# A change to a kernel

A Trainium2 kernel in Tile. Each change is traced through the code before it is run; then its result is given, and at the end why.

## The inputs

From the reference program:

~~~python
kernel_name = 'mk_seq_preln_d1_jaxref_r8_f7b0b5'
_drawn_inputs = setup_inputs
def setup_inputs(seed: int=0):
    np.random.seed(seed)
    _w = jnp.asarray
    def _L0_attn_setup():
        import jax, jax.numpy as jnp
        import numpy as np
        import math
        DIM, NHEAD, WINDOW = (128, 16, 128)
        DK = DIM // NHEAD
        key = jax.random.key(seed)
        k1, k2, k3 = jax.random.split(key, 3)
        x = jax.random.normal(k1, (4, 256, DIM), dtype=jnp.float32)
        w_qkv = jax.random.normal(k2, (3 * DIM, DIM), dtype=jnp.float32) * (1.0 / math.sqrt(DIM))
        w_proj = jax.random.normal(k3, (DIM, DIM), dtype=jnp.float32) * (1.0 / math.sqrt(DIM))
        return {'x': x, 'w_qkv': w_qkv, 'w_proj': w_proj}
    _L0_attn_in = _L0_attn_setup()
    def _L0_ffn_setup():
        import jax, jax.numpy as jnp
        import numpy as np
        TOPK = 8
        BN_EPS = 1e-05
        key = jax.random.key(seed)
        ks = jax.random.split(key, 5)
        b, n, d = (2, 128, 128)
        h, nk, kd = (8, 32, 128)
        ne = nk * nk
        scale = 0.02
        return {'inputs': jax.random.normal(ks[0], (b, n, d), jnp.float32), 'gamma': jnp.ones((d,), jnp.float32), 'beta': jnp.zeros((d,), jnp.float32), 'w_q': jax.random.normal(ks[1], (2 * h * kd, d), jnp.float32) * scale, 'keys': jax.random.normal(ks[2], (h, nk, 2, kd), jnp.float32) * scale, 'key_in': jax.random.normal(ks[3], (ne, d), jnp.float32) * scale, 'key_out': jax.random.normal(ks[4], (ne, d), jnp.float32) * scale}
    _L0_ffn_in = _L0_ffn_setup()
    _d = {'L0_attn_x': _L0_attn_in['x'], 'L0_attn_w_qkv': _L0_attn_in['w_qkv'], 'L0_attn_w_proj': _L0_attn_in['w_proj'], 'L0_ffn_gamma': _L0_ffn_in['gamma'], 'L0_ffn_beta': _L0_ffn_in['beta'], 'L0_ffn_w_q': _L0_ffn_in['w_q'], 'L0_ffn_keys': _L0_ffn_in['keys'], 'L0_ffn_key_in': _L0_ffn_in['key_in'], 'L0_ffn_key_out': _L0_ffn_in['key_out']}
    _x0 = _d['L0_attn_x']
    _d['L0_attn_x'] = jax.random.normal(jax.random.fold_in(jax.random.key(seed), 1), (16, 512, 128), dtype=_x0.dtype)
    del _x0
    return _d
def setup_inputs(seed=0):
    import zlib
    import numpy as np
    out = dict(_drawn_inputs(seed))
    spreads = {'L0_ffn_gamma': (1.0, 0.6), 'L0_ffn_beta': (0.0, 0.8)}
    factors = {'L0_ffn_w_q': 8.0, 'L0_ffn_keys': 8.0, 'L0_ffn_key_in': 8.0, 'L0_ffn_key_out': 8.0}
    for name, (base, spread) in spreads.items():
        noise = np.random.default_rng([zlib.crc32(name.encode()), seed]).standard_normal(out[name].shape)
        drawn = base * np.exp(spread * noise) if base else spread * noise
        out[name] = jnp.asarray(drawn.astype(out[name].dtype))
    for name, factor in factors.items():
        out[name] = (out[name] * factor).astype(out[name].dtype)
    return out
~~~

## The kernel

This version passes the check below.

~~~python
import math
from contextlib import ExitStack
from itertools import chain
import concourse.bass as bass
import concourse.tile as tile
from concourse import mybir
from concourse._compat import with_exitstack
from concourse.masks import make_identity
F32 = mybir.dt.float32
BF16 = mybir.dt.bfloat16
I32 = mybir.dt.int32
U32 = mybir.dt.uint32
U8 = mybir.dt.uint8
AF = mybir.ActivationFunctionType
ALU = mybir.AluOpType
AX = mybir.AxisListType
PSUM = bass.MemoryType.PSUM
P = 128
EPS = 1e-5
MASKED = 1e9
HIGHEST = 3.4028234663852886e38
LOWEST = -HIGHEST
def bc(ap, axis, n):
    ap = ap.unsqueeze(axis)
    shape = list(ap.shape)
    shape[axis] = n
    return ap.to_broadcast(shape)
def together(*steps):
    steps = list(steps)
    while steps:
        steps = [s for s in steps if next(s, steps) is not steps]
@with_exitstack
def kernel_body(
    ctx: ExitStack,
    tc: tile.TileContext,
    x: bass.AP,
    w_qkv: bass.AP,
    w_proj: bass.AP,
    gamma: bass.AP,
    beta: bass.AP,
    w_q: bass.AP,
    keys: bass.AP,
    key_in: bass.AP,
    key_out: bass.AP,
    out: bass.AP,
):
    nc = tc.nc
    B, T, D = x.shape
    NH = 16
    DK = D // NH
    NQ = T // P
    NG = NH // 4
    H, NK = keys.shape[0], keys.shape[1]
    NE = NK * NK
    NBLK = NE // P
    TOPK = 8
    CH = 4
    NCH = B // CH
    const = ctx.enter_context(tc.tile_pool(name="const", bufs=1))
    keep = ctx.enter_context(tc.tile_pool(name="keep", bufs=1))
    w_qkv_sb = const.tile([P, 3, D], F32, name="w_qkv_sb")
    nc.scalar.dma_start(w_qkv_sb, w_qkv.rearrange("(c o) d -> o c d", o=P))
    w_proj_sb = const.tile([P, D], F32, name="w_proj_sb")
    nc.scalar.dma_start(w_proj_sb, w_proj)
    xs = []
    for b in range(B):
        t = keep.tile([P, NQ, D], F32, name=f"x_{b}")
        nc.sync.dma_start(t, x[b].rearrange("(t p) d -> p t d", p=P))
        xs.append(t)
    ahead = ctx.enter_context(tc.tile_pool(name="ahead", bufs=2))
    gb = const.tile([P, 2], F32, name="gb")
    nc.scalar.dma_start(gb[:, 0:1], gamma.unsqueeze(1))
    nc.scalar.dma_start(gb[:, 1:2], beta.unsqueeze(1))
    NP, NC = P // 2, NE // (P // 2)
    key_out_sb = const.tile([P, NC, D], F32, name="key_out_sb")
    ident = const.tile([P, P], F32, name="ident")
    make_identity(nc, ident)
    ident_bf = const.tile([P, P], BF16, name="ident_bf")
    nc.vector.tensor_copy(ident_bf, ident)
    eps = const.tile([P, 1], F32, name="eps")
    nc.gpsimd.memset(eps, EPS)
    one = const.tile([P, 1], F32, name="one")
    nc.gpsimd.memset(one, 1.0)
    band_f = const.tile([P, 3, P], F32, name="band_f")
    nc.gpsimd.memset(band_f, 0.0)
    for i, sign in ((0, 1), (2, -1)):
        nc.gpsimd.affine_select(
            out=band_f[:, i], in_=band_f[:, i], compare_op=ALU.is_ge, fill=-MASKED,
            base=0, pattern=[[sign, P]], channel_multiplier=-sign,
        )
    band = const.tile([P, 3, P], BF16, name="band")
    nc.vector.tensor_copy(band, band_f)
    def counted(shape, pattern, dtype, name, base=0):
        t_i = const.tile([P] + shape, I32, name=f"{name}_i")
        nc.gpsimd.iota(t_i, pattern=pattern, base=base, channel_multiplier=0)
        if dtype == I32:
            return t_i
        t = const.tile([P] + shape, dtype, name=name)
        nc.vector.tensor_copy(t, t_i)
        return t
    nums_p = counted([NP], [[NC, NP]], F32, "nums_p")
    nums_c = counted([NC], [[1, NC]], F32, "nums_c")
    less_nums = const.tile([P, NP], BF16, name="less_nums")
    nc.vector.tensor_scalar_mul(less_nums, nums_p, -1.0)
    wqT = const.tile([P, D], F32, name="wqT")
    wkT = const.tile([P, D], F32, name="wkT")
    wvT = const.tile([P, D], F32, name="wvT")
    wprojT = const.tile([P, D], F32, name="wprojT")
    key_inT = const.tile([P, NC, NP], F32, name="key_inT")
    wsim = const.tile([P, H * 2 * NK], F32, name="wsim")
    xts = {}
    def load(b):
        xts[b] = ahead.tile([P, T], F32, tag="xt", name=f"xt_{b}")
        nc.sync.dma_start(xts[b], xT[b])
    far = ctx.enter_context(tc.tile_pool(name="far", bufs=1, space=bass.MemoryType.DRAM))
    xT = [far.tile([P, T], F32, name=f"xT_{b}") for b in range(B)]
    bn_st = keep.tile([P, B, 6], F32, name="bn_st")
    out_v = out.rearrange("b (t p) d -> b p t d", p=P)
    with ExitStack() as at:
        ln = at.enter_context(tc.tile_pool(name="ln", bufs=2))
        fix = at.enter_context(tc.tile_pool(name="fix", bufs=1))
        w2 = at.enter_context(tc.tile_pool(name="w2", bufs=2))
        w3 = at.enter_context(tc.tile_pool(name="w3", bufs=3))
        dr = at.enter_context(tc.tile_pool(name="dr", bufs=2, space=bass.MemoryType.DRAM))
        ps_s = at.enter_context(tc.tile_pool(name="ps_s", bufs=3, space=PSUM))
        ps_e = at.enter_context(tc.tile_pool(name="ps_e", bufs=3, space=PSUM))
        ps_o = at.enter_context(tc.tile_pool(name="ps_o", bufs=1, space=PSUM))
        ps_m = at.enter_context(tc.tile_pool(name="ps_m", bufs=1, space=PSUM))
        pw = at.enter_context(tc.tile_pool(name="pw", bufs=2))
        def mm(*args, **kw):
            tc.keep_in_program_order(nc.tensor.matmul(*args, **kw))
        def tr(out, in_, eye):
            tc.keep_in_program_order(nc.tensor.transpose(out, in_, eye))
        wt_ps = ps_e.tile([P, T], F32, tag="e", name="wt_ps")
        for c in range(3):
            tr(wt_ps[:, c * P : (c + 1) * P], w_qkv_sb[:, c], ident)
        tr(wt_ps[:, 3 * P :], w_proj_sb, ident)
        for c, w in enumerate((wqT, wkT, wvT, wprojT)):
            nc.vector.tensor_copy(w, wt_ps[:, c * P : (c + 1) * P])
        def weights_of_experts():
            for v in range(2):
                nc.sync.dma_start(
                    key_out_sb[v * NP : v * NP + NP], key_out.rearrange("(p c) d -> p c d", c=NC)
                )
            loads = [
                (f"key_in_{i}", key_in[4 * P * i : 4 * P * i + 4 * P].rearrange("(c p) d -> p c d", p=P))
                for i in range(2)
            ]
            loads.append(("keys", keys.rearrange("(c a) k p d -> (a k) c (p d)", c=2)))
            loads += [
                (f"w_q_{i}", w_q[4 * P * i : 4 * P * i + 4 * P].rearrange("(c k) d -> k c d", k=P))
                for i in range(4)
            ]
            raw = {}
            def fetch(i):
                if i < len(loads):
                    name, src = loads[i]
                    raw[i] = pw.tile([P, 4, D], F32, tag="raw", name=name)
                    dst = raw[i]
                    if name == "keys":
                        dst = dst.rearrange("q (c p) d -> q c (p d)", p=2)
                    nc.sync.dma_start(dst, src)
            fetch(0)
            fetch(1)
            yield
            yield
            yield
            keysT = fix.tile([P, 2, 2, P], F32, name="keysT")
            for i in range(len(loads)):
                w = raw.pop(i)
                ps = ps_m.tile([P, 4, P], F32, tag="m", name=f"prep_ps_{i}")
                if i < 3:
                    for c in range(4):
                        tr(ps[:, c], w[:, c], ident)
                else:
                    for c in range(4):
                        s, h = divmod(4 * (i - 3) + c, H)
                        mm(
                            ps[:, c, 0:NK], lhsT=w[:, c],
                            rhs=keysT[:, h // 4, s, (h % 4) * NK : (h % 4 + 1) * NK],
                            start=True, stop=True,
                        )
                if i < 2:
                    nc.scalar.copy(
                        key_inT[:, :, NP // 2 * i : NP // 2 * i + NP // 2],
                        ps.rearrange("d k (p c) -> d c (k p)", c=NC),
                    )
                elif i == 2:
                    nc.scalar.copy(keysT.rearrange("p c s k -> p (c s) k"), ps)
                else:
                    s, h = divmod(4 * (i - 3), H)
                    nc.scalar.copy(
                        wsim.rearrange("p (h s k) -> p h s k", s=2, k=NK)[:, h : h + 4, s],
                        ps[:, :, 0:NK],
                    )
                fetch(i + 2)
                yield
                yield
        VW = 32
        vaug = [fix.tile([P, NQ, NH, VW], F32, name=f"vaug_{i}") for i in range(3)]
        NR = 96
        zeros = fix.tile([P, T], BF16, name="zeros")
        nc.gpsimd.memset(zeros, 0.0)
        masked = fix.tile([P, 3 * P], BF16, name="masked")
        NU, NBUF = B * NG, 6
        qst = [fix.tile([P, 4, T], BF16, name=f"qst_{i}") for i in range(NBUF)]
        kst = [fix.tile([P, 4, T], BF16, name=f"kst_{i}") for i in range(NBUF)]
        def clear(i):
            nc.gpsimd.memset(qst[i].bitcast(F32), 0.0)
            nc.gpsimd.memset(kst[i].bitcast(I32), 0x3F803F80)
        clear(0)
        clear(1)
        pieced, attns, norms = {}, {}, {}
        tops, probs, outs = {}, {}, {}
        def ln_stats(bs, name, into):
            n = len(bs) * NQ
            mv = ln.tile([P, CH * NQ, 2], F32, tag=f"mv{name}", name=f"mv{name}_{bs[0]}", bufs=3)
            for i in range(n):
                st = ln.tile([P, 6], F32, tag="st", name=f"st{name}_{bs[0]}_{i}", bufs=4)
                nc.vector.bn_stats(st, xs[bs[i // NQ]][:, i % NQ])
                nc.vector.bn_aggr(mv[:, i], st)
                if i % NQ == NQ - 1:
                    yield
            rstd = ln.tile([P, CH * NQ], F32, tag=f"rs{name}", name=f"rs{name}_{bs[0]}", bufs=3)
            nc.scalar.activation(rstd[:, 0:n], mv[:, 0:n, 1], AF.Sqrt, bias=eps)
            nc.vector.reciprocal(rstd[:, 0:n], rstd[:, 0:n])
            for i, b in enumerate(bs):
                into[b] = mv[:, i * NQ : i * NQ + NQ], rstd[:, i * NQ : i * NQ + NQ]
            yield
        def normalised_T(b, mv, rstd, dst, tag):
            xn = w2.tile([P, NQ, D], F32, tag="xn", name=f"{tag}_{b}")
            for t in range(NQ):
                nc.gpsimd.tensor_scalar(
                    xn[:, t], xs[b][:, t], mv[:, t, 0:1], rstd[:, t : t + 1],
                    ALU.subtract, ALU.mult,
                )
                if t % 2:
                    yield
            ps = ps_m.tile([P, NQ, P], F32, tag="m", name=f"{tag}_ps_{b}")
            for t in range(NQ):
                tr(ps[:, t], xn[:, t], ident)
            nc.scalar.copy(dst, ps.rearrange("p t q -> p (t q)"))
            yield
        def pieces(full, dst, n):
            rest = w2.tile([P, T], F32, tag="rest", name=f"rest_{n}")
            nc.gpsimd.tensor_copy(dst[:, 0], full)
            yield
            nc.gpsimd.tensor_tensor(rest, full, dst[:, 0], ALU.subtract)
            yield
            nc.gpsimd.tensor_copy(dst[:, 1], rest)
            yield
            nc.gpsimd.tensor_tensor(dst[:, 2], rest, dst[:, 1], ALU.subtract)
            yield
        def prepare(b):
            xnT = w2.tile([P, T], F32, tag="xnT", name=f"xnT_{b}")
            yield from normalised_T(b, *norms.pop(b), xnT, "xn")
            for what, w in (("q", wqT), ("k", wkT)):
                ps = ps_m.tile([P, T], F32, tag="m", name=f"{what}_ps_{b}")
                mm(ps, lhsT=w, rhs=xnT, start=True, stop=True)
                full = w2.tile([P, T], F32, tag="full", name=f"{what}f_{b}")
                nc.scalar.mul(full, ps, 1.0 / math.sqrt(DK) if what == "q" else 1.0)
                yield
                pc = w2.tile([P, 3, T], BF16, tag="pc", name=f"{what}p_{b}")
                yield from pieces(full, pc, f"{what}_{b}")
                via = dr.tile([3, P, T], BF16, tag=f"{what}v", name=f"{what}v_{b}")
                nc.sync.dma_start(via.rearrange("s c t -> c s t"), pc)
                pieced[what, b] = via
            va = vaug[b % 3]
            if b < 3:
                nc.gpsimd.memset(va, 0.0)
                nc.gpsimd.memset(va[:, :, :, DK : DK + 1], 1.0)
            v_ps = ps_m.tile([P, NQ, NH, DK], F32, tag="m", name=f"v_ps_{b}")
            for t in range(NQ):
                mm(
                    v_ps[:, t].rearrange("p h k -> p (h k)"),
                    lhsT=xnT[:, t * P : (t + 1) * P], rhs=wvT, start=True, stop=True,
                )
            nc.scalar.copy(va[:, :, :, 0:DK], v_ps)
            yield
        def lay(n):
            b, g = divmod(n, NG)
            if 2 <= n < NBUF:
                clear(n)
            for what, st in (("q", qst[n % NBUF]), ("k", kst[n % NBUF])):
                src = pieced[what, b].rearrange("s (h d) t -> s d h t", d=DK)
                for i in range(3):
                    for j in range(3):
                        r = (3 * i + j) * DK
                        nc.sync.dma_start(
                            st[r : r + DK], src[i if what == "q" else j, :, 4 * g : 4 * g + 4]
                        )
            nc.sync.dma_start(qst[n % NBUF][NR : NR + 3], bc(zeros[0:3], 1, 4))
        def near(t):
            return [u for u in (t - 1, t, t + 1) if 0 <= u < NQ]
        def greatest(n, t):
            q, k = qst[n % NBUF], kst[n % NBUF]
            if t == 0:
                tops[n] = w2.tile([P, NQ, 4], F32, tag="mx", name=f"mx_{n}")
            us = near(t)
            k0, w = us[0] * P, len(us) * P
            from_u = P if t == 0 else 0
            for h in range(4):
                s_ps = ps_s.tile([P, 3, P], F32, tag="s", name=f"s_ps_{n}_{t}_{h}")
                s = s_ps.rearrange("p u k -> p (u k)")[:, 0:w]
                mm(
                    s, lhsT=q[:, h, t * P : (t + 1) * P], rhs=k[:, h, k0 : k0 + w],
                    start=True, stop=True,
                )
                nc.vector.tensor_tensor_reduce(
                    masked[:, 0:w], s, band.rearrange("p u k -> p (u k)")[:, from_u : from_u + w],
                    1.0, LOWEST, ALU.add, ALU.max, tops[n][:, t, h : h + 1],
                )
                yield
        def greatest_pieces(n):
            top = tops.pop(n)
            mp = w2.tile([P, NQ, 3, 4], BF16, tag="mp", name=f"mp_{n}")
            rest = w2.tile([P, NQ, 4], F32, tag="mr", name=f"mr_{n}")
            nc.gpsimd.tensor_scalar_mul(rest, top, -1.0)
            nc.gpsimd.tensor_copy(mp[:, :, 0], rest)
            nc.gpsimd.tensor_tensor(rest, rest, mp[:, :, 0], ALU.subtract)
            nc.gpsimd.tensor_copy(mp[:, :, 1], rest)
            nc.gpsimd.tensor_tensor(mp[:, :, 2], rest, mp[:, :, 1], ALU.subtract)
            tops[n] = mp
        def greatest_rows(n):
            mp = tops.pop(n)
            mT_ps = ps_m.tile([12, NQ, P], BF16, tag="m", name=f"mT_ps_{n}")
            for t in range(NQ):
                tr(mT_ps[:, t], mp[:, t].rearrange("p s h -> p (s h)"), ident_bf)
            mT = w2.tile([12, T], BF16, tag="mT", name=f"mT_{n}")
            nc.scalar.copy(mT, mT_ps.rearrange("r t q -> r (t q)"))
            for i in range(3):
                nc.sync.dma_start(qst[n % NBUF][NR + i : NR + i + 1], mT[4 * i : 4 * i + 4])
        def exponentials(n, u):
            q, k = qst[n % NBUF], kst[n % NBUF]
            ts = near(u)
            q0, w = ts[0] * P, len(ts) * P
            pT = w3.tile([P, 4, 3 * P], F32, tag="pT", name=f"pT_{n}_{u}")
            for h in range(4):
                e_ps = ps_e.tile([P, T], F32, tag="e", name=f"e_ps_{n}_{u}_{h}")
                mm(
                    e_ps[:, 0:w], lhsT=k[:, h, u * P : (u + 1) * P], rhs=q[:, h, q0 : q0 + w],
                    start=True, stop=True,
                )
                nc.scalar.activation(pT[:, h, 0:w], e_ps[:, 0:w], AF.Exp)
                if h % 2:
                    yield
            for t in ts:
                if t != u:
                    side = pT[:, :, (t - ts[0]) * P : (t - ts[0] + 1) * P]
                    sign = 1 if t < u else -1
                    nc.gpsimd.affine_select(
                        out=side, in_=side, compare_op=ALU.is_ge, fill=0.0, base=0,
                        pattern=[[0, 4], [sign, P]], channel_multiplier=-sign,
                    )
            probs[n, u] = pT
        def weigh(n, u):
            b, g = divmod(n, NG)
            ts = near(u)
            q0, w = ts[0] * P, len(ts) * P
            pT = probs.pop((n, u))
            if u == 0:
                outs[n] = ps_o.tile([P, T], F32, tag="o", name=f"o_ps_{n}")
            for j in range(4):
                mm(
                    outs[n][32 * j : 32 * j + 32, q0 : q0 + w], lhsT=vaug[b % 3][:, u, 4 * g + j],
                    rhs=pT[:, j, 0:w], start=u == 0, stop=u == NQ - 1, skip_group_check=True,
                )
            if u == NQ - 1:
                oT = w2.tile([P, T], F32, tag="oT", name=f"oT_{n}")
                nc.scalar.copy(oT, outs[n])
                outs[n] = oT
        def divide(n):
            b, g = divmod(n, NG)
            oT = outs.pop(n)
            if g == 0:
                attns[b] = w2.tile([P, NQ, NH, DK], F32, tag="attn", name=f"attn_{b}")
            t_ps = ps_m.tile([P, NQ, 4, VW], F32, tag="m", name=f"t_ps_{n}")
            for t in range(NQ):
                tr(t_ps[:, t].rearrange("p j k -> p (j k)"), oT[:, t * P : (t + 1) * P], ident)
            rec = w2.tile([P, NQ, 4], F32, tag="rec", name=f"rec_{n}")
            nc.vector.reciprocal(rec, t_ps[:, :, :, DK])
            nc.vector.tensor_tensor(
                attns[b][:, :, 4 * g : 4 * g + 4], t_ps[:, :, :, 0:DK], bc(rec, 3, DK), ALU.mult
            )
        def project(b):
            attn = attns.pop(b)
            a_ps = ps_m.tile([P, NQ, P], F32, tag="m", name=f"a_ps_{b}")
            for t in range(NQ):
                tr(a_ps[:, t], attn[:, t].rearrange("p h k -> p (h k)"), ident)
            aT = w2.tile([P, T], F32, tag="aT", name=f"aT_{b}")
            nc.scalar.copy(aT, a_ps.rearrange("p t q -> p (t q)"))
            yield
            y_ps = ps_m.tile([P, NQ, D], F32, tag="m", name=f"y_ps_{b}")
            for t in range(NQ):
                mm(y_ps[:, t], lhsT=aT[:, t * P : (t + 1) * P], rhs=wprojT, start=True, stop=True)
            nc.vector.tensor_add(xs[b], y_ps, xs[b])
        def second_norm(bs):
            into = {}
            yield from ln_stats(bs, "b", into)
            for b in bs:
                t = w2.tile([P, T], F32, tag="xiT", name=f"xiT_{b}")
                yield from normalised_T(b, *into[b], t, "xi")
                nc.vector.bn_stats(bn_st[:, b], t)
                nc.sync.dma_start(xT[b], t)
        AHEAD, LAID, LATE = 2, 4, 2
        for _ in ln_stats([0], "a", norms):
            pass
        preparing, beside, ending = iter(()), iter(()), iter(())
        for s in range(-2 * NG * NQ, (NU + 1) * NQ):
            n, u = divmod(s, NQ)
            b, g = divmod(n, NG)
            if g == u == 0 and b + 2 < B:
                preparing = prepare(b + 2)
            if g == u == 0 and b == -2:
                beside = chain(ln_stats([1], "a", norms), ln_stats([2, 3], "a", norms))
            if g == 2 and u == 0 and b == 0:
                beside = chain(beside, weights_of_experts())
            if u == 0 and g == 1 and b >= 0 and b % CH == 1 and b // CH + 1 < NCH:
                c = b // CH + 1
                beside = chain(beside, ln_stats(range(c * CH, c * CH + CH), "a", norms))
            if u == 0 and g == 2 and b % CH == 0 and b >= CH:
                beside = chain(beside, second_norm(range(b - CH, b)))
            if u == 0 and g == 1 and b == B - 1:
                beside = chain(beside, second_norm(range(B - CH, B - 1)))
                load(0)
                load(1)
            tops_of = greatest(n + AHEAD, u) if 0 <= n + AHEAD < NU else iter(())
            probs_of = exponentials(n, u) if 0 <= n < NU else iter(())
            next(tops_of, None)
            next(probs_of, None)
            next(tops_of, None)
            if 0 <= s - LATE < NU * NQ:
                weigh(*divmod(s - LATE, NQ))
            together(tops_of, probs_of)
            if u == 0 and 0 <= n + AHEAD - 1 < NU:
                greatest_pieces(n + AHEAD - 1)
            if u == 1 and 0 <= n + AHEAD - 1 < NU:
                greatest_rows(n + AHEAD - 1)
            if u == 2 and 0 <= n - 1 < NU:
                divide(n - 1)
                if n % NG == 0:
                    ending = project(n // NG - 1)
            elif u != 1:
                next(ending, None)
            next(preparing, None)
            if g == NG - 1 and u == NQ - 1:
                for _ in preparing:
                    pass
            next(beside, None)
            if u == NQ - 1 and 0 <= n + LAID < NU:
                lay(n + LAID)
        for _ in ending:
            pass
        for _ in chain(beside, second_norm([B - 1])):
            pass
    bn_mv = const.tile([P, 2], F32, name="bn_mv")
    nc.vector.bn_aggr(bn_mv, bn_st.rearrange("p b s -> p (b s)"))
    bn_a = const.tile([P, 1], F32, name="bn_a")
    nc.scalar.activation(bn_a, bn_mv[:, 1:2], AF.Sqrt, bias=eps)
    nc.vector.reciprocal(bn_a, bn_a)
    nc.vector.tensor_mul(bn_a, bn_a, gb[:, 0:1])
    b2 = ctx.enter_context(tc.tile_pool(name="b2", bufs=2))
    fix = ctx.enter_context(tc.tile_pool(name="fix_cols", bufs=1))
    ps_w = ctx.enter_context(tc.tile_pool(name="ps_w", bufs=2, space=PSUM))
    ps_u = ctx.enter_context(tc.tile_pool(name="ps_u", bufs=1, space=PSUM))
    ps_x = ctx.enter_context(tc.tile_pool(name="ps_x", bufs=3, space=PSUM))
    ps_t = ctx.enter_context(tc.tile_pool(name="ps_t", bufs=1, space=PSUM))
    HK = H * TOPK
    HT, QT = P // 2, P // 4
    NM = QT // 2
    HM = NM // 2
    halves = [slice(v * HT, v * HT + HT) for v in range(2)]
    class InOrder:
        def __init__(self, engine):
            self.engine = engine
        def __getattr__(self, name):
            op = getattr(self.engine, name)
            return lambda *args, **kw: tc.keep_in_program_order(op(*args, **kw))
    pe, dve, act, pool = (InOrder(e) for e in (nc.tensor, nc.vector, nc.scalar, nc.gpsimd))
    cols = []
    for m in range(2):
        col = fix.tile([P, 2, NM, 2, NC], F32, name=f"cols_{m}")
        pool.memset(col, 0.0)
        cols.append(col)
    xbs, downs, gels, gs, ups, outs_T = {}, {}, {}, {}, {}, {}
    sims, tops, cands, idxs, bytes_of, steps_of = {}, {}, {}, {}, {}, {}
    bests, ws, shares, places, shifts, words, nums, turned = {}, {}, {}, {}, {}, {}, {}, {}
    mines, rows, weights = {}, {}, {}
    def scale(b):
        xb = b2.tile([P, T], F32, tag="xb", name=f"xb_{b}")
        dve.tensor_scalar(xb, xts[b], bn_mv[:, 0:1], bn_a, ALU.subtract, ALU.mult)
        act.activation(xb, xb, AF.Identity, bias=gb[:, 1:2])
        xbs[b] = xb
    def down(b, k):
        if k == 0:
            gels[b] = b2.tile([P, NC, NQ, 2, QT], F32, tag="gel", name=f"gel_{b}")
        xt_v = xts[b].rearrange("d (t s v n) -> d v t s n", s=2, v=2, n=QT)
        d_ps = ps_x.tile([P, 2, NQ, 2, QT], F32, tag="x", name=f"dn_ps_{b}_{k}")
        for i in range(2):
            for v in range(2):
                pe.matmul(
                    d_ps[halves[v], i], lhsT=key_inT[:, 2 * k + i], rhs=xt_v[:, v],
                    start=i == 0, stop=i == 1, skip_group_check=True,
                )
        downs[b, k] = d_ps
    def gelu(b, k):
        act.activation(gels[b][:, 2 * k : 2 * k + 2], downs.pop((b, k)), AF.Gelu)
    def score(j):
        b, t = divmod(j, NQ)
        sims[j] = ps_x.tile([P, 2 * H, NK], F32, tag="x", name=f"sim_ps_{j}")
        pe.matmul(
            sims[j].rearrange("p c k -> p (c k)"), lhsT=xbs[b][:, t * P : (t + 1) * P], rhs=wsim,
            start=True, stop=True,
        )
    def take_scores(j):
        sim = b2.tile([P, 2 * H, NK], F32, tag="sim", name=f"sim_{j}")
        act.copy(sim, sims[j])
        sims[j] = sim
    def best_keys(j):
        top = b2.tile([P, H, 2, TOPK], F32, tag="top", name=f"top_{j}")
        tops[j] = top
        for c in range(2 * H):
            dve.max(top[:, c // 2, c % 2], sims[j][:, c])
            if c == 3:
                yield
    def sums_of_keys(j):
        cand = b2.tile([P, H, TOPK, TOPK], F32, tag="cand", name=f"cand_{j}")
        top = tops[j]
        pool.tensor_tensor(cand, bc(top[:, :, 0], 3, TOPK), bc(top[:, :, 1], 2, TOPK), ALU.add)
        cands[j] = cand
    def where_keys(j):
        idx = b2.tile([P, H, 2, TOPK], U32, tag="idx", name=f"idx_{j}")
        sim, top = sims.pop(j), tops.pop(j)
        for c in range(2 * H):
            dve.max_index(idx[:, c // 2, c % 2], top[:, c // 2, c % 2], sim[:, c])
        idxs[j] = idx
    def pack_keys(j):
        packed = b2.tile([P, H, 2, TOPK], U8, tag="packed", name=f"packed_{j}")
        act.copy(packed, idxs.pop(j))
        words_of = packed.rearrange("p h s k -> p (h s k)").bitcast(I32)
        words_of = words_of.rearrange("p (h s u) -> p s h u", h=H, s=2)
        step = b2.tile([P, 2, H], I32, tag="step", name=f"step_{j}")
        pool.tensor_tensor(step, words_of[:, :, :, 1], words_of[:, :, :, 0], ALU.subtract)
        bytes_of[j], steps_of[j] = words_of, step
    def best_sums(j):
        best = b2.tile([P, H, TOPK], F32, tag="best", name=f"best_{j}")
        for h in range(H):
            dve.max(best[:, h], cands[j][:, h].rearrange("p a b -> p (a b)"))
        bests[j] = best
    def less_greatest(j):
        w = b2.tile([P, H, TOPK], F32, tag="w", name=f"w_{j}")
        pool.tensor_tensor(w, bests[j], bc(bests[j][:, :, 0], 2, TOPK), ALU.subtract)
        act.activation(w, w, AF.Exp)
        ws[j] = w
    def where_sums(j):
        place = b2.tile([P, H, TOPK], U32, tag="place", name=f"place_{j}")
        best, cand = bests.pop(j), cands.pop(j)
        for h in range(H):
            dve.max_index(place[:, h], best[:, h], cand[:, h].rearrange("p a b -> p (a b)"))
        place = place.rearrange("p h k -> p (h k)")
        upper = b2.tile([P, 2, HK], U32, tag="upper", name=f"upper_{j}")
        shift = b2.tile([P, 2, HK], U32, tag="shift", name=f"shift_{j}")
        for i, right in enumerate((5, 2)):
            dve.tensor_scalar(
                upper[:, i], place, right, 1, ALU.logical_shift_right, ALU.bitwise_and
            )
        places[j], shifts[j] = upper, shift
        for i, left in enumerate((0, 3)):
            dve.tensor_scalar(
                shift[:, i], place, left, 24, ALU.logical_shift_left, ALU.bitwise_and
            )
    def pick_words(j):
        upper = places.pop(j).bitcast(I32).rearrange("p s (h k) -> p s h k", h=H)
        word = b2.tile([P, 2, H, TOPK], I32, tag="word", name=f"word_{j}")
        pool.tensor_tensor(word, upper, bc(steps_of.pop(j), 3, TOPK), ALU.mult)
        pool.tensor_tensor(word, word, bc(bytes_of.pop(j)[:, :, :, 0], 3, TOPK), ALU.add)
        words[j] = word
    def share_of(j):
        w = ws.pop(j)
        zs = b2.tile([P, H], F32, tag="zs", name=f"zs_{j}")
        dve.tensor_reduce(zs, w, AX.X, ALU.add)
        dve.reciprocal(zs, zs)
        share = b2.tile([P, H, TOPK], F32, tag="share", name=f"share_{j}")
        pool.tensor_tensor(share, w, bc(zs, 2, TOPK), ALU.mult)
        shares[j] = share
    def numbers(j):
        key = words.pop(j).rearrange("p s h k -> p s (h k)").bitcast(U32)
        dve.tensor_tensor(key, key, shifts.pop(j), ALU.logical_shift_right)
        num = b2.tile([P, 3, HK], U32, tag="num", name=f"num_{j}")
        dve.tensor_scalar(num[:, 0], key[:, 0], NK - 1, 5, ALU.bitwise_and, ALU.logical_shift_left)
        dve.tensor_scalar(num[:, 1], key[:, 1], NC, None, ALU.bitwise_and)
        dve.tensor_scalar(num[:, 2], key[:, 1], NC - 1, None, ALU.bitwise_and)
        nums[j] = num
    def turn(j):
        num = b2.tile([P, 3, HK], BF16, tag="num_bf", name=f"num_bf_{j}")
        act.copy(num, nums.pop(j))
        x_ps = ps_t.tile([P, 3, HT], F32, tag="t", name=f"x_ps_{j}")
        share = shares.pop(j).rearrange("p h k -> p (h k)")
        for i, (to, what, eye) in enumerate((
            (2, share, ident), (0, num[:, 0], ident_bf), (0, num[:, 1], ident_bf),
            (1, num[:, 2], ident_bf),
        )):
            for v in range(2):
                pe.matmul(
                    x_ps[halves[v], to], lhsT=what, rhs=eye[:, halves[v]],
                    start=i == 0, stop=i != 1, skip_group_check=True,
                )
        p_bf = b2.tile([P, HT], BF16, tag="p_bf", name=f"p_bf_{j}")
        act.copy(p_bf, x_ps[:, 0])
        wT = b2.tile([P, HT], F32, tag="wT", name=f"wT_{j}")
        act.copy(wT, x_ps[:, 2])
        turned[j] = x_ps, p_bf, wT
    def some(t, m, rows_of=slice(0, P)):
        return t.rearrange("p (v m n) -> p m v n", v=2, m=2)[rows_of, m]
    def ones_of_c(j):
        mine = b2.tile([P, 2, 2, NM, NC], BF16, tag="mine", name=f"mine_{j}")
        dve.tensor_tensor(
            mine.rearrange("p v m n c -> p (v m n) c"), bc(turned[j][0][:, 1], 2, NC),
            bc(nums_c, 1, HT), ALU.is_equal,
        )
        mines[j] = mine
    def weights_at_c(j, m):
        for s in range(2):
            pool.tensor_tensor(
                cols[m][halves[s], :, :, s], mines[j][halves[s], :, m],
                bc(some(turned[j][2], m, halves[s]), 3, NC), ALU.mult,
            )
    def ones_of_p(j, m):
        dve.tensor_tensor(
            rows[j, m][:, 0], bc(some(turned[j][0][:, 0], m)[:, 0], 2, NP), bc(nums_p, 1, NM),
            ALU.is_equal,
        )
    def other_ones_of_p(j, m):
        rows[j, m] = b2.tile([P, 2, NM, NP], F32, tag="row", name=f"row_{j}_{m}")
        for n in range(0, NM, HM):
            off_ps = ps_x.tile([P, HM, NP], F32, tag="x", name=f"off_ps_{j}_{m}_{n}")
            for start, rhs in (
                (True, bc(some(turned[j][1], m)[:, 1, n : n + HM], 2, NP)),
                (False, bc(less_nums, 1, HM)),
            ):
                pe.matmul(off_ps, lhsT=ident_bf, rhs=rhs, start=start, stop=not start)
            off_p = b2.tile([P, HM, NP], BF16, tag="off_p", name=f"off_p_{j}_{m}_{n}")
            act.activation(off_p, off_ps, AF.Square)
            act.activation(rows[j, m][:, 1, n : n + HM], off_p, AF.Relu, bias=one, scale=-1.0)
    def weigh(j, m):
        row, col = rows.pop((j, m)), cols[m]
        w_ps = ps_w.tile([P, NM, 2 * NC], F32, tag="w", name=f"w_ps_{j}_{m}")
        for n in range(NM):
            for v in range(2):
                pe.matmul(
                    w_ps[halves[v], n], lhsT=row[:, v, n],
                    rhs=col[:, v, n].rearrange("p s c -> p (s c)"),
                    start=n == 0, stop=True, skip_group_check=True,
                )
        weights[j, m] = w_ps
    def take_weights(j, m):
        b, t = divmod(j, NQ)
        if t == m == 0:
            gs[b] = b2.tile([P, NC, NQ, 2, QT], F32, tag="g", name=f"g_{b}")
        g = gs[b][:, :, t, :, m * NM : m * NM + NM]
        act.copy(g, weights.pop((j, m)).rearrange("p n (s c) -> p c s n", s=2))
    def weigh_experts(j, m):
        b, t = divmod(j, NQ)
        g = gs[b][:, :, t, :, m * NM : m * NM + NM]
        pool.tensor_tensor(g, g, gels[b][:, :, t, :, m * NM : m * NM + NM], ALU.mult)
    def up(b, cs):
        if 0 in cs:
            ups[b] = ps_u.tile([P, 2, 512], F32, tag="u", name=f"up_ps_{b}")
        for c in cs:
            for v in range(2):
                pe.matmul(
                    ups[b][:, v, 0 : T // 2], lhsT=key_out_sb[halves[v], c],
                    rhs=gs[b][halves[v], c].rearrange("p t s n -> p (t s n)"),
                    start=c == 0, stop=c == NC - 1,
                )
        if NC - 1 in cs:
            oT = b2.tile([P, 2 * NQ, 2, QT], F32, tag="oT", name=f"oT_{b}")
            act.copy(oT, ups.pop(b)[:, :, 0 : T // 2].rearrange("d v (t n) -> d t v n", n=QT))
            outs_T[b] = oT
    def finish(b):
        oT = outs_T.pop(b)
        o_ps = ps_x.tile([P, NQ, D], F32, tag="x", name=f"o_ps_{b}")
        for t in range(NQ):
            pe.transpose(
                o_ps[:, t], oT[:, 2 * t : 2 * t + 2].rearrange("d s v n -> d (s v n)"), ident
            )
        outs_T[b] = o_ps
    def store(b):
        o_sb = b2.tile([P, NQ, D], F32, tag="o_sb", name=f"o_sb_{b}")
        dve.tensor_add(o_sb, outs_T.pop(b), xs[b])
        nc.sync.dma_start(out_v[b], o_sb)
    NB = B * NQ
    scale(0)
    score(0)
    take_scores(0)
    for _ in best_keys(0):
        pass
    sums_of_keys(0)
    for k in range(3):
        down(0, k)
        gelu(0, k)
    def fill(i, place):
        b, t = divmod(i, NQ)
        k = 2 * (t - 1)
        if t % 2:
            if b + 1 == B:
                return
            if place == 0:
                for n in range(3):
                    down(b + 1, k + n)
                gelu(b + 1, k)
                gelu(b + 1, k + 1)
            else:
                down(b + 1, k + 3)
                gelu(b + 1, k + 2)
                gelu(b + 1, k + 3)
        elif t == 0:
            if b > 1:
                up(b - 2, range(8, 14) if place == 0 else range(14, NC))
        elif b > 0:
            up(b - 1, range(6) if place == 0 else range(6, 8))
    for i in range(NB + 1):
        b, t = divmod(i, NQ)
        now, before, behind = i < NB, i > 0, i + 1 < NB
        if now:
            where_keys(i)
            if t == 0 and 0 < b < B - 1:
                load(b + 1)
        if behind:
            score(i + 1)
        if before:
            take_weights(i - 1, 0)
            weigh(i - 1, 1)
        if now:
            pack_keys(i)
        if behind:
            take_scores(i + 1)
        if now:
            best_sums(i)
            less_greatest(i)
        if before:
            weigh_experts(i - 1, 0)
            take_weights(i - 1, 1)
        if i == 0:
            for k in range(3, 8):
                down(0, k)
                gelu(0, k)
        if t == 1 and b > 1:
            finish(b - 2)
        fill(i, 0)
        if now:
            where_sums(i)
            pick_words(i)
            share_of(i)
        if t == 1 and b > 1:
            store(b - 2)
        if before:
            weigh_experts(i - 1, 1)
        if not now:
            break
        tops_of = best_keys(i + 1) if behind else iter(())
        next(tops_of, None)
        numbers(i)
        for _ in tops_of:
            pass
        turn(i)
        other_ones_of_p(i, 0)
        ones_of_c(i)
        if behind:
            sums_of_keys(i + 1)
        weights_at_c(i, 0)
        ones_of_p(i, 0)
        other_ones_of_p(i, 1)
        ones_of_p(i, 1)
        weights_at_c(i, 1)
        fill(i, 1)
        weigh(i, 0)
        if t == 2 and b + 1 < B:
            scale(b + 1)
    up(B - 2, range(14, NC))
    finish(B - 2)
    store(B - 2)
    up(B - 1, range(NC))
    finish(B - 1)
    store(B - 1)
_INS = [
    "L0_attn_x", "L0_attn_w_qkv", "L0_attn_w_proj", "L0_ffn_gamma", "L0_ffn_beta",
    "L0_ffn_w_q", "L0_ffn_keys", "L0_ffn_key_in", "L0_ffn_key_out",
]
_OUTS = [((16, 512, 128), "float32")]
def kernel(**inputs):
    import numpy as _np
    import concourse.bacc as _bacc
    import concourse.tile as _tile
    from concourse import mybir as _mybir
    from concourse.bass_utils import run_bass_kernel_spmd as _run
    nc = _bacc.Bacc("TRN2", target_bir_lowering=False, num_devices=1)
    arrays, args = {}, []
    for name in _INS:
        a = _np.ascontiguousarray(inputs[name])
        arrays[f"in_{name}_dram"] = a
        args.append(
            nc.dram_tensor(
                f"in_{name}_dram", a.shape, _mybir.dt.from_np(a.dtype), kind="ExternalInput"
            ).ap()
        )
    for i, (shape, dtype) in enumerate(_OUTS):
        dt = _mybir.dt.from_np(_np.dtype(dtype))
        args.append(nc.dram_tensor(f"out_{i}_dram", shape, dt, kind="ExternalOutput").ap())
    with _tile.TileContext(nc) as tc:
        kernel_body(tc, *args)
    r = _run(nc, [arrays], core_ids=[0])
    got = tuple(r.results[0][f"out_{i}_dram"] for i in range(len(_OUTS)))
    return got[0]
~~~

## The check

Each version is built for the chip and then run in the instruction-level simulator with its race detector on. The run must end, and the outputs must be finite and agree with the reference within bounds. A version can fail by a data race, a semaphore race, a deadlock, NaN or inf, wrong values, a read of memory that it has not written, or a refusal by the build. The simulator fills memory that was never written with NaN and refuses most reads of bytes that still belong to an earlier tile. Tile gives a tile its slot at its first write; tiles of one tag take their slots in the order in which the code first writes them, while other ready work may be reordered; a deadlock over slots is found when the kernel is built.

## Change 1, to the kernel above

~~~diff
--- before.py
+++ after.py
@@ -459,12 +459,16 @@
     nc.scalar.activation(bn_a, bn_mv[:, 1:2], AF.Sqrt, bias=eps)
     nc.vector.reciprocal(bn_a, bn_a)
     nc.vector.tensor_mul(bn_a, bn_a, gb[:, 0:1])
+    bn_b = const.tile([P, 1], F32, name="bn_b")
+    nc.vector.tensor_mul(bn_b, bn_mv[:, 0:1], bn_a)
+    nc.vector.tensor_sub(bn_b, gb[:, 1:2], bn_b)
     b2 = ctx.enter_context(tc.tile_pool(name="b2", bufs=2))
     fix = ctx.enter_context(tc.tile_pool(name="fix_cols", bufs=1))
     ps_w = ctx.enter_context(tc.tile_pool(name="ps_w", bufs=2, space=PSUM))
     ps_u = ctx.enter_context(tc.tile_pool(name="ps_u", bufs=1, space=PSUM))
     ps_x = ctx.enter_context(tc.tile_pool(name="ps_x", bufs=3, space=PSUM))
     ps_t = ctx.enter_context(tc.tile_pool(name="ps_t", bufs=1, space=PSUM))
+    ps_h = ctx.enter_context(tc.tile_pool(name="ps_h", bufs=1, space=PSUM))
     HK = H * TOPK
     HT, QT = P // 2, P // 4
     NM = QT // 2
@@ -485,11 +489,10 @@
     xbs, downs, gels, gs, ups, outs_T = {}, {}, {}, {}, {}, {}
     sims, tops, cands, idxs, bytes_of, steps_of = {}, {}, {}, {}, {}, {}
     bests, ws, shares, places, shifts, words, nums, turned = {}, {}, {}, {}, {}, {}, {}, {}
-    mines, rows, weights = {}, {}, {}
+    mines, rows, weights, here = {}, {}, {}, {}
     def scale(b):
         xb = b2.tile([P, T], F32, tag="xb", name=f"xb_{b}")
-        dve.tensor_scalar(xb, xts[b], bn_mv[:, 0:1], bn_a, ALU.subtract, ALU.mult)
-        act.activation(xb, xb, AF.Identity, bias=gb[:, 1:2])
+        act.activation(xb, xts[b], AF.Identity, bias=bn_b, scale=bn_a)
         xbs[b] = xb
     def down(b, k):
         if k == 0:
@@ -521,7 +524,7 @@
         tops[j] = top
         for c in range(2 * H):
             dve.max(top[:, c // 2, c % 2], sims[j][:, c])
-            if c == 3:
+            if c == 7:
                 yield
     def sums_of_keys(j):
         cand = b2.tile([P, H, TOPK, TOPK], F32, tag="cand", name=f"cand_{j}")
@@ -559,7 +562,8 @@
             dve.max_index(place[:, h], best[:, h], cand[:, h].rearrange("p a b -> p (a b)"))
         place = place.rearrange("p h k -> p (h k)")
         upper = b2.tile([P, 2, HK], U32, tag="upper", name=f"upper_{j}")
-        shift = b2.tile([P, 2, HK], U32, tag="shift", name=f"shift_{j}")
+        here[j] = ps_h.tile([P, 3, HT], F32, tag="h", name=f"h_ps_{j}")
+        shift = here[j][:, 1:3].bitcast(U32)
         for i, right in enumerate((5, 2)):
             dve.tensor_scalar(
                 upper[:, i], place, right, 1, ALU.logical_shift_right, ALU.bitwise_and
@@ -577,15 +581,17 @@
         words[j] = word
     def share_of(j):
         w = ws.pop(j)
-        zs = b2.tile([P, H], F32, tag="zs", name=f"zs_{j}")
-        dve.tensor_reduce(zs, w, AX.X, ALU.add)
-        dve.reciprocal(zs, zs)
+        zs = b2.tile([P, H, TOPK // 2], F32, tag="zs", name=f"zs_{j}")
+        pool.tensor_tensor(zs, w[:, :, 0:4], w[:, :, 4:8], ALU.add)
+        pool.tensor_tensor(zs[:, :, 0:2], zs[:, :, 0:2], zs[:, :, 2:4], ALU.add)
+        pool.tensor_tensor(zs[:, :, 0], zs[:, :, 0], zs[:, :, 1], ALU.add)
         share = b2.tile([P, H, TOPK], F32, tag="share", name=f"share_{j}")
-        pool.tensor_tensor(share, w, bc(zs, 2, TOPK), ALU.mult)
+        pool.tensor_tensor(share, w, bc(zs[:, :, 0], 2, TOPK), ALU.mult)
         shares[j] = share
     def numbers(j):
-        key = words.pop(j).rearrange("p s h k -> p s (h k)").bitcast(U32)
-        dve.tensor_tensor(key, key, shifts.pop(j), ALU.logical_shift_right)
+        key = shifts.pop(j)
+        word = words.pop(j).rearrange("p s h k -> p s (h k)").bitcast(U32)
+        dve.tensor_tensor(key, word, key, ALU.logical_shift_right)
         num = b2.tile([P, 3, HK], U32, tag="num", name=f"num_{j}")
         dve.tensor_scalar(num[:, 0], key[:, 0], NK - 1, 5, ALU.bitwise_and, ALU.logical_shift_left)
         dve.tensor_scalar(num[:, 1], key[:, 1], NC, None, ALU.bitwise_and)
@@ -594,21 +600,21 @@
     def turn(j):
         num = b2.tile([P, 3, HK], BF16, tag="num_bf", name=f"num_bf_{j}")
         act.copy(num, nums.pop(j))
-        x_ps = ps_t.tile([P, 3, HT], F32, tag="t", name=f"x_ps_{j}")
-        share = shares.pop(j).rearrange("p h k -> p (h k)")
+        x_ps = ps_t.tile([P, 2, HT], F32, tag="t", name=f"x_ps_{j}")
+        share, h_ps = shares.pop(j).rearrange("p h k -> p (h k)"), here.pop(j)
         for i, (to, what, eye) in enumerate((
-            (2, share, ident), (0, num[:, 0], ident_bf), (0, num[:, 1], ident_bf),
-            (1, num[:, 2], ident_bf),
+            (x_ps[:, 0], num[:, 0], ident_bf), (x_ps[:, 0], num[:, 1], ident_bf),
+            (x_ps[:, 1], num[:, 2], ident_bf), (h_ps[:, 0], share, ident),
         )):
             for v in range(2):
                 pe.matmul(
-                    x_ps[halves[v], to], lhsT=what, rhs=eye[:, halves[v]],
-                    start=i == 0, stop=i != 1, skip_group_check=True,
+                    to[halves[v]], lhsT=what, rhs=eye[:, halves[v]],
+                    start=i in (0, 3), stop=i != 0, skip_group_check=True,
                 )
         p_bf = b2.tile([P, HT], BF16, tag="p_bf", name=f"p_bf_{j}")
         act.copy(p_bf, x_ps[:, 0])
         wT = b2.tile([P, HT], F32, tag="wT", name=f"wT_{j}")
-        act.copy(wT, x_ps[:, 2])
+        act.copy(wT, h_ps[:, 0])
         turned[j] = x_ps, p_bf, wT
     def some(t, m, rows_of=slice(0, P)):
         return t.rearrange("p (v m n) -> p m v n", v=2, m=2)[rows_of, m]
@@ -665,17 +671,17 @@
         pool.tensor_tensor(g, g, gels[b][:, :, t, :, m * NM : m * NM + NM], ALU.mult)
     def up(b, cs):
         if 0 in cs:
-            ups[b] = ps_u.tile([P, 2, 512], F32, tag="u", name=f"up_ps_{b}")
+            ups[b] = ps_u.tile([P, 2, T // 2], F32, tag="u", name=f"up_ps_{b}")
         for c in cs:
             for v in range(2):
                 pe.matmul(
-                    ups[b][:, v, 0 : T // 2], lhsT=key_out_sb[halves[v], c],
+                    ups[b][:, v], lhsT=key_out_sb[halves[v], c],
                     rhs=gs[b][halves[v], c].rearrange("p t s n -> p (t s n)"),
-                    start=c == 0, stop=c == NC - 1,
+                    start=c == v == 0, stop=c == NC - 1, skip_group_check=True,
                 )
         if NC - 1 in cs:
             oT = b2.tile([P, 2 * NQ, 2, QT], F32, tag="oT", name=f"oT_{b}")
-            act.copy(oT, ups.pop(b)[:, :, 0 : T // 2].rearrange("d v (t n) -> d t v n", n=QT))
+            act.copy(oT, ups.pop(b).rearrange("d v (t n) -> d t v n", n=QT))
             outs_T[b] = oT
     def finish(b):
         oT = outs_T.pop(b)
~~~

### Trace

1. The diff, hunk by hunk.
- A new const tile `bn_b` [P,1] is made from `bn_mv`, `bn_a` and `gb`. A PSUM pool `ps_h` with one buffer is added.
- `scale` becomes one activation with `scale=bn_a, bias=bn_b`. A dict `here` is added.
- `best_keys` yields after c == 7 instead of c == 3.
- `where_sums`: `shift` moves from SBUF to `here[j][:, 1:3]`, a PSUM tile [P,3,64].
- `share_of`: the DVE reduce and reciprocal go, and three Pool adds come in over `zs` [P,8,4]. The last operation reads `zs[:, :, 0]`.
- `numbers`: the output goes into the PSUM view, and `word` is read from SBUF.
- `turn`: `x_ps` shrinks to [P,2,64], the share product goes to `h_ps[:, 0]`, and the start and stop flags are renumbered.
- `up`: `ups[b]` shrinks from [P,2,512] to [P,2,256], with `start=c == v == 0`.

2. PSUM space. `ps_w` takes 16*32*4 = 2048 B in each of 2 buffers, so 2 banks. `ps_u` takes 2*256*4 = 2048 B, 1 bank. `ps_x` takes 3, `ps_t` 1 and `ps_h` 1. The sum is 8 of 8 banks. The attention pools close with `at`, so they do not count.

3. `scale`. The old result is (x - mean)*a + beta. The new one is x*a + (beta - mean*a), with `bn_b` = `gb[:, 1:2]` - mean*a. `bn_b` is written after `bn_a` has been multiplied by gamma. An activation takes [P,1] pointer operands for both scale and bias. The two forms agree up to fp32 rounding.

4. `best_keys`. The generator yields once. In the main loop `next(tops_of, None)` runs c = 0..7, and the later `for _ in tops_of` runs c = 8..15. For tile 0 the for loop drains it. All 16 segments of `top` are written before `sums_of_keys`.

5. `shift` in PSUM. HK = 64 and HT = 64, so `here[j][:, 1:3]` is [P,2,64] and matches `place` for i = 0 and 1. The writer is DVE with a 4-byte dtype, which PSUM accepts. Does Pool ever read it? `pick_words` uses `places`, `steps_of` and `bytes_of`, all in SBUF, and `shifts` is popped only in `numbers`. No Pool operand is in PSUM.

6. `numbers`. `dve.tensor_tensor(key, word, key, ...)` has one SBUF and one PSUM input, which keeps to the limit of one PSUM tensor input. The output covers its own in1 element for element. The argument order is word shifted right by the shift amount, as before. The three `num` lines then read `key` and write SBUF, and all stay on DVE.

7. `turn`, flags. i = 0 writes `x_ps[:, 0]` with start for v = 0 (partitions 0-63) and v = 1 (64-127), so each clears its own quadrants. i = 1 adds onto `x_ps[:, 0]`, giving num0 + num1. i = 2 goes to `x_ps[:, 1]` without start, where the bits are clear, and overwrites. i = 3 starts in the separate `h_ps` bank. stop is false only at i = 0, the first half of the pair. The matmul never reads the shift words in columns 64..191 of `h_ps`, and clearing bits leaves data in place.

8. `h_ps` ordering. Can the i = 3 matmul write the bank while DVE still reads `key`? On the PE queue it follows i = 0..2, which need `num_bf`, copied from `nums`, which is written after the last read of `key`. The same tile also carries tracked dependencies. For slot reuse, where_sums(1) writes shift only after the wT copy of turn(0). That copy needs PE and ACT work issued earlier in the code, so no cycle appears. The last j = 63 is alike.

9. `share_of`, by hand for one head. Let w0..w7 be exp(best - best0), so w0 = 1. The first add gives zs = [w0+w4, w1+w5, w2+w6, w3+w7]. The second gives zs0 = w0+w4+w2+w6 and zs1 = w1+w5+w3+w7. The third gives zs0 = S, the full sum. The in-place adds touch only their own elements, and every read byte has a writer. Each Pool lane stays on its own partitions, so no core reads what another wrote.

10. What uses S? Before the change, `dve.reciprocal(zs, zs)` preceded `ALU.mult`, so share = w / S. That reciprocal is now removed, and the new line is `pool.tensor_tensor(share, w, bc(zs[:, :, 0], 2, TOPK), ALU.mult)`. So share = w * S. Is 1/S applied elsewhere? `less_greatest` only takes exp. `turn` multiplies share by the identity, `wT` is a plain copy, and `weights_at_c` multiplies by `wT` once. `take_weights`, `weigh_experts`, `up` and `store` hold no division. Nothing restores it.

11. Size of the error. The share of each head is off by S*S. S lies between 1 and 8: with w = [1, 0.4, 0.3, 0.1, ...] S is about 1.9 and the factor about 3.6. The inputs scale `w_q`, `keys`, `key_in` and `key_out` by 8, so the expert branch is a substantial part of the output beside `xs[b]`. The values stay finite, since w <= 1 and S <= 8. The error does not depend on the schedule.

12. `up`. c = 0, v = 0 starts and clears the whole bank on all four quadrants. c = 0, v = 1 finds clear bits and overwrites columns 256..511. Later c accumulate, and c = 15 ends both. With M = 128 the arithmetic is right. The final copy reads [P,2,256] as before.

13. `up`, collision. v = 0 reads `key_out_sb[0:64]` and v = 1 reads `key_out_sb[64:128]`, which are different row tiles. Formerly the 512-wide halves put them in two banks; now both write one. The Trainium skill's PSUM page says that writes from different row tiles into one bank and quadrant can collide, and that software must order them. Queue order alone does not. This is a real hazard on the chip. Whether the check's race detector models concurrency of row tiles is not shown by the printed lines.

14. Weighing. The lost reciprocal in `share_of` is certain on every schedule and gives finite wrong shares in every tile. The shared bank in `up` is a possible data race that would be reported earlier if the detector covers it. Shapes, space, operand legality and slot order close. The forecast is wrong values, with the bank conflict as second candidate.

Verdict before the run: it gives wrong values (chance of passing: 3 in 100).

### Result

The version failed with a data race.

~~~text
PsumBankConflict: PSUM bank conflict (core 0): PE WRITE(up_ps_0_14183) and the earlier PE WRITE(up_ps_0_14183) both use PSUM bank 2, partitions 0-31, and nothing orders them: the earlier instruction is PE instruction #6925 and engine PE is only synchronized with PE instructions through #6855. PSUM collision: two Tensor Engine matmuls from different row tiles (stationary operands at SBUF partitions 0 and 64, tiling mode 64x128) write the same PSUM bank quadrant (partitions 0-127 and 0-127) without ordering. The PE array runs different row tiles of one tiling mode concurrently; on trn2 this is NRT error 1004 (PSUM_COLLISION) at 4 or more fp32 columns per matmul and silently wrong sums at 1-2 columns.
Prior Instruction I-14184 :  PE Matmult out=[dt.float32@up_ps_0_14183_set:[[512, 128], [1, 256]]] in=[dt.float32@g_0_13029_set:[[4096, 64], [1, 256]], dt.float32@key_out_sb_103_set:[[2048, 64], [1, 128]]] start_tensor_calc=True stop_tensor_calc=False tile_size=(64, 128) tile_position=(0, 0) 
Current Instruction I-14185 :  PE Matmult out=[dt.float32@up_ps_0_14183_set+256:[[512, 128], [1, 256]]] in=[dt.float32@g_0_13029_set+262144:[[4096, 64], [1, 256]], dt.float32@key_out_sb_103_set+131072:[[2048, 64], [1, 128]]] start_tensor_calc=False stop_tensor_calc=False tile_size=(64, 128) tile_position=(64, 0) 
~~~

## Trying a fix

Step 13 found it: `I-14184` and `I-14185`, row tiles at SBUF partitions 0 and 64, both write `up_ps_0` in bank 2. Each half needs its own bank; folding `h_ps` into `ps_t` keeps the total at eight and `shift` in PSUM. Step 10's reciprocal returns too.

~~~diff
--- before.py
+++ after.py
@@ -469,5 +469,4 @@
     ps_x = ctx.enter_context(tc.tile_pool(name="ps_x", bufs=3, space=PSUM))
     ps_t = ctx.enter_context(tc.tile_pool(name="ps_t", bufs=1, space=PSUM))
-    ps_h = ctx.enter_context(tc.tile_pool(name="ps_h", bufs=1, space=PSUM))
     HK = H * TOPK
     HT, QT = P // 2, P // 4
@@ -563,6 +562,6 @@
         place = place.rearrange("p h k -> p (h k)")
         upper = b2.tile([P, 2, HK], U32, tag="upper", name=f"upper_{j}")
-        here[j] = ps_h.tile([P, 3, HT], F32, tag="h", name=f"h_ps_{j}")
-        shift = here[j][:, 1:3].bitcast(U32)
+        here[j] = ps_t.tile([P, 5, HT], F32, tag="t", name=f"x_ps_{j}")
+        shift = here[j][:, 3:5].bitcast(U32)
         for i, right in enumerate((5, 2)):
             dve.tensor_scalar(
@@ -586,4 +585,5 @@
         pool.tensor_tensor(zs[:, :, 0:2], zs[:, :, 0:2], zs[:, :, 2:4], ALU.add)
         pool.tensor_tensor(zs[:, :, 0], zs[:, :, 0], zs[:, :, 1], ALU.add)
+        dve.reciprocal(zs[:, :, 0], zs[:, :, 0])
         share = b2.tile([P, H, TOPK], F32, tag="share", name=f"share_{j}")
         pool.tensor_tensor(share, w, bc(zs[:, :, 0], 2, TOPK), ALU.mult)
@@ -601,19 +601,18 @@
         num = b2.tile([P, 3, HK], BF16, tag="num_bf", name=f"num_bf_{j}")
         act.copy(num, nums.pop(j))
-        x_ps = ps_t.tile([P, 2, HT], F32, tag="t", name=f"x_ps_{j}")
-        share, h_ps = shares.pop(j).rearrange("p h k -> p (h k)"), here.pop(j)
+        share, x_ps = shares.pop(j).rearrange("p h k -> p (h k)"), here.pop(j)
         for i, (to, what, eye) in enumerate((
             (x_ps[:, 0], num[:, 0], ident_bf), (x_ps[:, 0], num[:, 1], ident_bf),
-            (x_ps[:, 1], num[:, 2], ident_bf), (h_ps[:, 0], share, ident),
+            (x_ps[:, 1], num[:, 2], ident_bf), (x_ps[:, 2], share, ident),
         )):
             for v in range(2):
                 pe.matmul(
                     to[halves[v]], lhsT=what, rhs=eye[:, halves[v]],
-                    start=i in (0, 3), stop=i != 0, skip_group_check=True,
+                    start=i == 0, stop=i != 0, skip_group_check=True,
                 )
         p_bf = b2.tile([P, HT], BF16, tag="p_bf", name=f"p_bf_{j}")
         act.copy(p_bf, x_ps[:, 0])
         wT = b2.tile([P, HT], F32, tag="wT", name=f"wT_{j}")
-        act.copy(wT, h_ps[:, 0])
+        act.copy(wT, x_ps[:, 2])
         turned[j] = x_ps, p_bf, wT
     def some(t, m, rows_of=slice(0, P)):
@@ -672,15 +671,15 @@
     def up(b, cs):
         if 0 in cs:
-            ups[b] = ps_u.tile([P, 2, T // 2], F32, tag="u", name=f"up_ps_{b}")
+            ups[b] = ps_u.tile([P, 2, 512], F32, tag="u", name=f"up_ps_{b}")
         for c in cs:
             for v in range(2):
                 pe.matmul(
-                    ups[b][:, v], lhsT=key_out_sb[halves[v], c],
+                    ups[b][:, v, 0 : T // 2], lhsT=key_out_sb[halves[v], c],
                     rhs=gs[b][halves[v], c].rearrange("p t s n -> p (t s n)"),
-                    start=c == v == 0, stop=c == NC - 1, skip_group_check=True,
+                    start=c == 0, stop=c == NC - 1,
                 )
         if NC - 1 in cs:
             oT = b2.tile([P, 2 * NQ, 2, QT], F32, tag="oT", name=f"oT_{b}")
-            act.copy(oT, ups.pop(b).rearrange("d v (t n) -> d t v n", n=QT))
+            act.copy(oT, ups.pop(b)[:, :, 0 : T // 2].rearrange("d v (t n) -> d t v n", n=QT))
             outs_T[b] = oT
     def finish(b):
~~~

The halves of `ups[b]` get separate banks, so no two row tiles share one. PSUM is 2 + 2 + 3 + 1 = 8 banks, and the merged tile takes 1280 B of its bank. Its slot is now claimed at the shift write, after every reader of the previous tile in program order, so no cycle is expected. The share product overwrites clear bits, and `1/S` is back. Residual risk is a refusal of the strided views. Chance of passing: 88 in 100.

The patched version passed the check.

The run confirms that the bank conflict is gone and the values agree; it was not run on a chip. The patch cures the fault. "Each half needs its own bank" is too strong: ordering the two writes would also serve. Given up are the one-bank `ups` tile, the separate `ps_h` bank, so shift writes now wait for the previous `x_ps` readers, and a DVE-free `share_of`. The reciprocal was not tested alone.

## Why change 1 failed

The rule that decides the case is in the Trainium skill's PSUM page: different row tiles may not write one bank quadrant at the same time, and software has to order them. Queue order on PE does not. The passing kernel used the same row tiles, but `[P, 2, 512]` gave each `v` its own 2 KiB bank. A chip is harmed too: at 256 columns per matmul it is a PSUM collision.

The trace in hindsight. Step 13 found the cause, then left open "Whether the check's race detector models concurrency of row tiles". Step 14 ranked it second. The check prints that the race detector is on and that a data race fails a version. The row tiles, the single bank and the lack of any wait between adjacent matmuls all follow from printed lines, so the conflict deserved first rank. It is met at the first `up(0, range(6))`, before any output can be compared.

Step 12's "the arithmetic is right" holds only if the two writes are ordered, which step 13 denies. Step 2 counted 8 banks correctly but did not say that `ps_h` fits only because `ups` gave up the bank that kept its halves apart.

The lost reciprocal of steps 10 and 11 follows from the code, since share = w * S. No run compared values with that fault in place. The patched version has `dve.reciprocal(zs[:, :, 0], zs[:, :, 0])` after the Pool adds.

To carry over. When a change lets the matmuls of two slices write one PSUM bank in the same quadrant, as shrinking a tile can, check the start partitions of the stationary operands that write them. If they are different row tiles of one tiling mode with no ordering beyond the PE queue, rank the conflict ahead of any later wrong value.
